# A change to a kernel

A Trainium2 kernel in raw Bass. Each change is traced through the code before it is run; then its result is given, and at the end why.

## The inputs

The reference program's inputs, by name, type and shape:

~~~text
x: float32 [32, 128, 128]
ctx_1024: float32 [32, 128, 128]
L0_xattn_Wg: float32 [128, 8]
L0_xattn_bg: float32 [8]
L0_xattn_W1: float32 [8, 128, 512]
L0_xattn_b1: float32 [8, 512]
L0_xattn_W2: float32 [8, 512, 128]
L0_xattn_b2: float32 [8, 128]
L0_ffn_Wg: float32 [16, 128]
L0_ffn_W1: float32 [16, 128, 128]
L0_ffn_b1: float32 [16, 128]
L0_ffn_W2: float32 [16, 128, 128]
L0_ffn_b2: float32 [16, 128]
L0_ffn_W3: float32 [16, 128, 128]
L0_ffn_b3: float32 [16, 128]
L1_xattn_Wq: float32 [128, 128]
L1_xattn_Wk: float32 [128, 128]
L1_xattn_Wv: float32 [128, 128]
L1_xattn_bv: float32 [128]
L1_xattn_Wo: float32 [128, 128]
L1_xattn_bo: float32 [128]
L1_ffn_ln_gamma: float32 [128]
L1_ffn_ln_beta: float32 [128]
L1_ffn_fc1_q: int32 [128, 512]
L1_ffn_fc1_scales: float32 [1, 512]
L1_ffn_fc1_bias: float32 [512]
L1_ffn_fc2_q: int32 [512, 128]
L1_ffn_fc2_scales: float32 [4, 128]
L1_ffn_fc2_bias: float32 [128]
~~~

## The kernel

This version passes the check below. Parts that the changes do not touch are left out, as marked.

~~~python
import numpy as np
import concourse.bass as bass
from concourse import mybir
from contextlib import ExitStack
F32 = mybir.dt.float32
F32R = mybir.dt.float32r
BF16 = mybir.dt.bfloat16
F16 = mybir.dt.float16
I32 = mybir.dt.int32
U32 = mybir.dt.uint32
ALU = mybir.AluOpType
ACT = mybir.ActivationFunctionType
AX = mybir.AxisListType.X
P = 128
NB = 8
BT = 512
NT = BT // P
TT = NB * NT
NH2 = 2
TH = TT // NH2
BH = NB // NH2
EPS = 1e-5
EA, FA = 8, 512
CA = FA // P
EB = 16
# ... lines 26 to 33 left out
RB = P + EB
NH, HD = 16, 8
HG = 4
SG = NH // HG
MASKED = -1e30
# ... lines 39 to 42 left out
def build(nc, x, ctxT, first, early, c_kv, c_ones, a_w1, a_b1, a_w2, b_w1, b_w3, b_last, b_w2, late, b_b2, c_w, d_fc1, d_fc2, d_scales, out):
    with ExitStack() as ctx:
        def sb(name, shape, dt=F32):
            return ctx.enter_context(nc.sbuf_tensor(name, shape, dt))
        def sem(name):
            return ctx.enter_context(nc.semaphore(name))
        hid_ps = [ctx.enter_context(nc.psum_tensor(f"hid_ps{k}", [P, BT], F32)) for k in range(4)]
        y_ps = [ctx.enter_context(nc.psum_tensor(f"y_ps{k}", [P, BT], F32)) for k in range(2)]
        cb_ps = ctx.enter_context(nc.psum_tensor("cb_ps", [P, BT], F32))
        tr_ps = ctx.enter_context(nc.psum_tensor("tr_ps", [P, BT], F32))
        xt_a = nc.dram_tensor("a_tokens", (TH * P, P), F32, kind="Internal").ap()
        xs_a = nc.dram_tensor("a_slots", (GA * BT, P), F32, kind="Internal").ap()
        ys_a = [nc.dram_tensor(f"a_rows{h}", (GA * BT, P), F32, kind="Internal").ap() for h in range(NH2)]
        xt_b = [nc.dram_tensor(f"b_tokens{h}", (TH * P, RB), F32, kind="Internal").ap() for h in range(NH2)]
        ys_b = [nc.dram_tensor(f"b_rows{h}", (GB * BT, P), F32, kind="Internal").ap() for h in range(NH2)]
        brow = nc.dram_tensor("bias_rows", (3, EA * P), BF16, kind="Internal").ap()
        k_half = nc.dram_tensor("k_halves", (2, NB * P, BT), F32, kind="Internal").ap()
        k_img = nc.dram_tensor("k_strips", (STEPS * P, BT), F32, kind="Internal").ap()
        v_img = nc.dram_tensor("v_rows", (NB * P, VW), F32, kind="Internal").ap()
        nought = nc.dram_tensor("nought", (P, NT * BT), F32, kind="Internal").ap()
        X = sb("X", [P, NB * BT])
# ... lines 64 to 74 left out
        zb = sb("zb", [P, 2, BT])
        sg = sb("sg", [P, 2, BT])
# ... lines 77 to 81 left out
        brows = sb("brows", [P, 8 * BT], BF16)
        rt = sb("rt", [P, 4 * TH * EB])
        ident = sb("ident", [P, P])
        ident16 = sb("ident16", [P, P], BF16)
        before16 = sb("before16", [P, P], BF16)
        ones16 = sb("ones16", [P, P], BF16)
        pick = sb("pick", [P, 3, P], BF16)
        pickcol = sb("pickcol", [P, 3])
        maskq = sb("maskq", [P, P], BF16)
        lower, upper = sb("lower", [P, EA, EA], BF16), sb("upper", [P, EA, EA], BF16)
        firsts = sb("firsts", [P, 2 * EA + GA * NT + 1])
        wga, bga, iot = firsts[:, 0:EA], firsts[:, EA:2 * EA], firsts[:, 2 * EA:]
# ... lines 94 to 96 left out
        reset = sb("reset", [P, TH * EB], BF16)
# ... lines 98 to 118 left out
        def spread(v, *dims):
            return bass.AP(v.tensor, v.offset, [list(v.ap[0])] + [list(d) for d in dims])
# ... lines 121 to 161 left out
        BIASW = EA * P // P
# ... lines 163 to 165 left out
        bias16 = zb[:, 1, 0:2 * BIASW].bitcast(BF16)[:, 0:3 * BIASW].rearrange("p (k w) -> p k w", k=3)
        gates = sb("gates", [P, NH2, 2, TH])
        gap = sb("gap", [P, NH2, TH])
        idx_a = sb("idx_a", [P, NH2, 2, TH], I32)
        idx_b = sb("idx_b", [P, NH2, 2, TH], I32)
        eid_a = sb("eid_a", [P, NH2, GA * NT], I32)
        eid_b = sb("eid_b", [P, NH2, GA * NT], I32)
        idx_sa = sb("idx_sa", [P, GA * NT], I32)
        idx_sb = sb("idx_sb", [P, NH2, GB * NT], I32)
        gsel = sb("gsel", [P, NH2, GB * NT, NG])
        w4 = sb("w4", [P, 3, NT, EG])
        wbs = spread(wide[:, 0, 0, P:P + EB], [RB, TH], [1, EB])
        small = sb("small", [P, 4, GA * NT])
        wtmp = small[:, 2:4].rearrange("p k n -> p (k n)")[:, 0:NT * EG * NG]
        mx8 = raw[:, 1, 0:8 * TH].rearrange("p (t k) -> p t k", t=TH)
        in_first, in_late = sem("in_first"), sem("in_late")
# ... lines 182 to 194 stand in the diff
        cleared = sem("cleared")
        filled_a = sem("filled_a")
        tab_a, tab_b = sem("tab_a"), [sem(f"tab_b{h}") for h in range(NH2)]
        hots, inv_mm, slots_ready = sem("hots"), sem("inv_mm"), sem("slots_ready")
        w_sel, row_a = sem("w_sel"), sem("row_a")
        var_s, rstd_s, xn_a, nb_ready = sem("var_s"), sem("rstd_s"), sem("xn_a"), sem("nb_ready")
# ... lines 201 to 266 left out
        def mm3(dst, wh, wl, xh, xl, start=True, stop=True):
# ... lines 268 to 270 left out
        class Chain:
# ... lines 272 to 276 left out
            def __call__(self, ins):
                ins.then_inc(dve, 1)
                self.n += 1
                self.eng.wait_ge(dve, self.base + self.n)
# ... lines 281 to 285 left out
        NRAW_A = len(raw_src)
        EQ = BT // P
        for src, wh, wl in ((b_w1, bw1h, bw1l), (b_w3, bw3h, bw3l)):
# ... lines 289 to 317 left out
        def tiles_of(q):
            return min(NT, SA - q % GA * NT) if q < QA else min(NT, SB - (q - QA) % GB * NT)
        def landed(q):
            if GA <= q < QA:
                return x_ld[q % 3], sum(16 for m in range(GA, q + 1) if m % 3 == q % 3)
            return x_got[q % 3], sum(16 * tiles_of(m) for m in range(q % 3, q + 1, 3) if not GA <= m < QA and m not in FIRST)
# ... lines 324 to 330 left out
        SPLIT_P = 4
        ctx2 = yg[:].rearrange("p r k v -> p (r k v)")
        HT = BH * BT
        block = ctx.enter_context(nc.Block())
        @block.sync
        def _(sp):
# ... lines 337 to 343 stand in the diff
                    sp.wait_ge(raw_lo[lo_engine(m)], lo_count(m))
                dst = raw_buf(k)[:, 0:raw_src[k][0].shape[1]]
                sp.dma_start(dst if k < NRAW_C else dst.bitcast(I32), raw_src[k][0]).then_inc(in_raw[raw_slot(k)], 16)
            def fill_a(g0, g1):
# ... lines 348 to 363 stand in the diff
            sp.wait_ge(cleared, 1)
            sp.dma_start(brows[6:9, 0:EA * P], brow).then_inc(bias_row, 16)
            sp.wait_ge(x_tile[2], 32)
            for b in range(BH, NB):
                sp.dma_start(X[:, b * BT:(b + 1) * BT].rearrange("p (t d) -> p t d", t=NT),
                             x[b * BT:(b + 1) * BT, :].rearrange("(t p) d -> p t d", p=P)).then_inc(in_x[BH], 16)
            sp.wait_ge(cleared, 2)
            for k in range(4):
                fill_a(k * GA // 4, (k + 1) * GA // 4)
            sp.dma_start(nought.rearrange("p (c d) -> p c d", d=BT), spread(sg[:, 1, :], [0, NT], [1, BT])).then_inc(filled_a, 16)
# ... lines 374 to 380 left out
            def load_ctx(i):
# ... lines 382 to 385 left out
                sp.dma_start(ctx2[:, u:u + BT], ctxT[:, b * BT:(b + 1) * BT]).then_inc(in_ctx[b % BH], 16)
# ... lines 387 to 393 left out
            def lay_k(i):
                b = KVB[i]
                sp.wait_ge(k_st[i % 2], 32 * (i // 2 + 1))
                for r in range(3):
                    dst = k_img[b * SG * P:(b + 1) * SG * P, :].rearrange("(n r) c -> n r c", r=4 * HD)
                    src = k_half[r // 2, b * P:(b + 1) * P, :].rearrange("(n r) c -> n r c", r=HD)
                    sp.dma_start(dst[:, r * HD:(r + 1) * HD, :], src).then_inc(k_done, 16)
# ... lines 401 to 411 left out
            def load_tail():
                sp.wait_ge(b_sum, NB - 1)
                sp.dma_start(scales[:], d_scales.rearrange("p (k n) -> p k n", k=2)).then_inc(in_aside, 16)
                load_raw(NRAW_C)
                load_raw(NRAW_C + 1)
# ... lines 417 to 420 left out
            def store_rows(q):
                if q < QA:
                    sp.wait_ge(a_y, 2 * q + 2)
                    h, g = divmod(q, GA)
                    dst = ys_a[h][g * BT:(g + 1) * BT, :]
                else:
                    sp.wait_ge(b_y, 2 * (q - QA) + 2)
                    h, g = divmod(q - QA, GB)
                    dst = ys_b[h][g * BT:(g + 1) * BT, :]
                sp.dma_start(dst.rearrange("(p j) d -> p (j d)", j=NT), yo[:, q % 2, :]).then_inc(y_st[q % 2], 16)
            sp.wait_ge(slots_ready, 1)
# ... lines 432 to 438 stand in the diff
            sp.dma_start(wkv, c_kv).then_inc(in_late, 16)
            for q in range(QA + QB):
# ... lines 441 to 499 left out
        def _(pool):
            g = nc.gpsimd
            n = 0
            def step(ins):
                nonlocal n
                ins.then_inc(const_step, 1)
                n += 1
                pool.wait_ge(const_step, n)
            g.memset(mhalf[:], -0.5)
            step(g.memset(ident[:], 0.0))
            step(g.affine_select(out=ident[:], in_=ident[:], compare_op=ALU.not_equal, fill=1.0, base=0,
                                 pattern=[[-1, P]], channel_multiplier=1))
            step(g.affine_select(out=less_last, in_=ident[:], compare_op=ALU.not_equal, fill=-1.0, base=1 - P,
                                 pattern=[[0, P]], channel_multiplier=1))
            g.memset(wide[:, :, :, P - 1:P], 1.0)
            step(g.memset(lower[:], 1.0))
            step(g.memset(upper[:], 1.0))
            step(g.affine_select(out=lower[:], in_=lower[:], compare_op=ALU.is_gt, fill=0.0, base=0,
                                 pattern=[[1, EA], [-1, EA]], channel_multiplier=0))
            step(g.affine_select(out=upper[:], in_=upper[:], compare_op=ALU.is_ge, fill=0.0, base=0,
                                 pattern=[[-1, EA], [1, EA]], channel_multiplier=0))
            g.memset(ones16[:], 1.0)
            step(g.memset(before16[:], 1.0))
# ... lines 523 to 535 stand in the diff
                g.tensor_tensor(rstds[:, t0:t0 + NT], vepss[:, t0:t0 + NT], mhalf[:, 0, :], ALU.pow).then_inc(rstd_s, 1)
            def split_low(k):
                _, wh, wl = raw_src[k]
                pool.wait_ge(raw_hi, k + 1)
                g.tensor_tensor(wl, raw_view(k), wh.bitcast(F32), ALU.subtract).then_inc(raw_lo[lo_engine(k)], 1)
            def scatter_a(b, lo=0, hi=2 * NT):
                i = b % BH
                if b == BH and lo == 0:
                    pool.wait_ge(idx_ready, 2)
                    pool.wait_ge(filled_a, 64)
                pool.wait_ge(xn_a, i + 1)
                for jk in range(lo, hi):
                    j, k = divmod(jk, 2)
# ... lines 549 to 556 stand in the diff
                    h = (q - QA) // GB
                    pool.wait_ge(slots_ready, h + 2)
                    pool.wait_ge(tab_b[h], 16)
                if q >= 3:
# ... lines 561 to 567 stand in the diff
                        h, gq = divmod(q - QA, GB)
                        src, rows, w = xt_b[h], idx_sb[:, h, gq * NT + j:gq * NT + j + 1], RB
                    g.indirect_dma_start(xr[:, q % 3, j * RB:j * RB + w], None, src,
                                         bass.IndirectOffsetOnAxis(ap=rows.bitcast(U32), axis=0)
                                         ).then_inc(x_tile[min(j, 2)] if q in FIRST else x_got[q % 3], 16)
# ... lines 573 to 589 left out
            def gather_b(b, lo=0, hi=2 * NT):
# ... lines 591 to 594 left out
                for jk in range(lo, hi):
# ... lines 596 to 600 left out
            def rows_b_landed(h):
                total = [0, 0]
                for q in range(QA + (h + 1) * GB):
# ... lines 604 to 617 stand in the diff
            gather_slots(4)
            gather_slots(5)
            power(6, 7)
# ... lines 621 to 623 left out
            gather_slots(6)
            scatter_a(5, 4, 8)
            gather_slots(7)
            scatter_a(6, 0, 4)
            gather_slots(8)
            scatter_a(6, 4, 8)
            gather_slots(9)
# ... lines 631 to 681 left out
            def mask_keys(s, b):
                pool.wait_ge(c_exp, NT * s + b + 1)
                g.affine_select(out=prob[b], in_=prob[b], compare_op=ALU.is_gt, fill=0.0, base=1,
                                pattern=[[0, HG], [P, P]], channel_multiplier=-(P + 1)).then_inc(c_mask, 1)
# ... lines 686 to 710 left out
        def ln_stats(eng, link, off):
# ... lines 712 to 719 left out
            nc.vector.scalar_tensor_tensor(veps[:, 1, :], veps[:, 0, :], EPS, mv[:, :, 1],
                                           op0=ALU.mult, op1=ALU.add).then_inc(var_ready, 1)
# ... lines 722 to 727 left out
        def _(eng):
# ... lines 729 to 732 left out
            def split_low(k):
                eng.wait_ge(raw_hi, k + 1)
                _, wh, wl = raw_src[k]
                v.tensor_tensor(wl, raw_view(k), wh.bitcast(F32), ALU.subtract).then_inc(raw_lo[lo_engine(k)], 1)
# ... lines 737 to 747 left out
            def tile_bases(E, tmpc):
# ... lines 749 to 752 left out
                tiles, base = (small[:, k, 0:E] for k in range(2))
# ... lines 754 to 757 left out
            def tile_experts(E, h, G, tmpc, eid):
                tiles, base, end, ef = (small[:, k, :] for k in range(4))
# ... lines 760 to 772 left out
            def place_rows(E, sel0, sel1, pp, tmpc, halves):
                excl, base = cb_ps[:, 0:TH * E], small[:, 1, :]
                posf, posi = slot_ints(tmpc)
                p0, p1 = (pp[:, k * TH * E:(k + 1) * TH * E].rearrange("p (t e) -> p t e", e=E) for k in range(2))
                link(v.scalar_tensor_tensor(p0, spread(base, [0, TH], [1, E]), float(P),
                                            excl.rearrange("p (t e) -> p t e", e=E), op0=ALU.mult, op1=ALU.add))
                link(v.tensor_tensor(p1, p0, sel1, ALU.mult))
                link(v.tensor_tensor(p0, p0, sel0, ALU.mult))
                link(v.tensor_reduce(posf, pp[:, 0:2 * TH * E].rearrange("p (t e) -> p t e", e=E), AX, ALU.add))
                link(v.tensor_copy(posi[:, 0], posf))
                if halves:
                    v.tensor_scalar(posi[:, 1], posi[:, 0], P - 1, None, ALU.bitwise_and)
                    link(v.tensor_scalar(posi[:, 2], posi[:, 0], 7, None, ALU.logical_shift_right))
                    v.tensor_copy(lohi16[:, 0:2 * TH], posi[:, 1])
                    link(v.tensor_copy(lohi16[:, 2 * TH:], posi[:, 2]))
# ... lines 788 to 795 left out
            def tile_hots(n, buf):
                hot = buf[:, 0:2 * TH * n].rearrange("p (k n) -> p k n", k=2 * TH)
                link(v.tensor_tensor(hot, spread(io16[:], [0, 2 * TH], [1, n]), spread(lohi16[:, 2 * TH:], [1, 2 * TH], [0, n]),
                                     ALU.is_equal))
                hot4 = buf[:, 0:2 * TH * n].rearrange("p (k t n) -> p k t n", k=2, t=TH)
                v.tensor_tensor(hot4, hot4, spread(id16[:], [0, 2], [1, TH], [0, n]), ALU.mult).then_inc(hots, 1)
            def row_hots(c, buf):
                v.tensor_tensor(buf.rearrange("p (k r) -> p k r", r=P), spread(io16[:], [0, TH], [1, P]),
                                spread(lohi16[:, c * TH:], [1, TH], [0, P]), ALU.is_equal).then_inc(hots, 1)
            def inverted(part, n, dst):
                eng.wait_ge(inv_mm, CH * (part + 1))
                v.tensor_copy(dst, cb_ps[:, 2 * P:2 * P + n]).then_inc(slots_ready, 1)
            lgas = [u.rearrange("p (t e) -> p t e", e=EA) for u in (rt[:, 0:TH * EA], sg[:, 0, 2 * TH * EA:3 * TH * EA])]
            mxa = rt[:, TH * EA:2 * TH * EA].rearrange("p (t e) -> p t e", e=EA)
            ixa = rt[:, 2 * TH * EA:3 * TH * EA].bitcast(U32).rearrange("p (t e) -> p t e", e=EA)
            ixf = rt[:, 3 * TH * EA:3 * TH * EA + 2 * TH].rearrange("p (k t) -> p k t", k=2)
            s0a, s1a = (rt[:, 3 * TH * EA + 2 * TH + k * TH * EA:3 * TH * EA + 2 * TH + (k + 1) * TH * EA]
                        .rearrange("p (t e) -> p t e", e=EA) for k in range(2))
# ... lines 814 to 823 stand in the diff
                    ins = v.max(mxa[:, t, :], lga[:, t, :])
                link(ins)
                v.tensor_tensor(gap[:, h], mxa[:, :, 1], mxa[:, :, 0], ALU.subtract).then_inc(exp_in, 1)
            def find_a(h):
                for t in range(TH):
                    ins = v.max_index(ixa[:, t, :], mxa[:, t, :], lgas[h][:, t, :])
                link(ins)
            def choose_a(h):
                v.tensor_copy(ixf[:, 0], ixa[:, :, 0])
                link(v.tensor_copy(ixf[:, 1], ixa[:, :, 1]))
                v.tensor_tensor(s0a, spread(iotan, [0, TH], [1, EA]), spread(ixf[:, 0], [1, TH], [0, EA]), ALU.is_equal)
                link(v.tensor_tensor(s1a, spread(iotan, [0, TH], [1, EA]), spread(ixf[:, 1], [1, TH], [0, EA]), ALU.is_equal))
                if h:
                    eng.wait_ge(counted, h)
                v.tensor_tensor(m16[:].rearrange("p (t e) -> p t e", e=EA), s0a, s1a, ALU.add).then_inc(chosen, 1)
# ... lines 839 to 843 left out
            def stats(b):
                t0 = (b % BH) * NT
                for t in range(NT):
                    ins = v.bn_stats(st[:, t, :], X[:, b * BT + t * P:b * BT + (t + 1) * P])
                link(ins)
                v.memset(carry[:], 0.0)
                for t in range(NT):
                    ins = v.bn_aggr(mvs[:, t0 + t, :], st[:, t, :])
                link(ins)
                v.tensor_scalar_add(vepss[:, t0:t0 + NT], mvs[:, t0:t0 + NT, 1], EPS).then_inc(var_s, 1)
            def apply_rows(b, dst, pitch):
                for t in range(NT):
                    tt = (b % BH) * NT + t
                    ins = v.tensor_scalar(dst[:, t * pitch:t * pitch + P - 1], X[:, b * BT + t * P:b * BT + (t + 1) * P - 1],
                                          mvs[:, tt, 0:1], rstds[:, tt:tt + 1], ALU.subtract, ALU.mult)
                return ins
            def apply_a(b):
                i = b % BH
                eng.wait_ge(rstd_s, b + 1)
                eng.wait_ge(tab_a, 16 * BH)
                apply_rows(b, wide[:, i].rearrange("p t d -> p (t d)"), RB).then_inc(xn_a, 1)
            def shifts(b, n=1):
                t0 = (b % BH) * NT
# ... lines 867 to 876 stand in the diff
            link(v.tensor_copy(bias16[:, 1], biasq[:, 0]))
# ... lines 878 to 909 stand in the diff
            def combine_a(b, k):
                h, i = divmod(b, BH)
                if k == 0:
                    eng.wait_ge(y_ld[b % 2], 16 * 2 * NT * (b // 2 + 1))
                for j in range(NT):
                    t = i * NT + j
                    xs = X[:, b * BT + j * P:b * BT + (j + 1) * P]
                    ins = v.scalar_tensor_tensor(xs, yg[:, b % 2, k, j * P:(j + 1) * P], gates[:, h, k, t:t + 1], xs,
                                                 op0=ALU.mult, op1=ALU.add)
                ins.then_inc(a_sum, 1)
                eng.wait_ge(a_sum, 2 * b + k + 1)
            def combine_b(b):
                eng.wait_ge(y_ld[b % 2], 16 * 2 * NT * (NB // 2 + b // 2 + 1))
                xs = X[:, b * BT:(b + 1) * BT]
                link(v.tensor_tensor(xs, xs, yg[:, b % 2, 0], ALU.add))
                v.tensor_tensor(xs, xs, yg[:, b % 2, 1], ALU.add).then_inc(b_sum, 1)
# ... lines 926 to 976 left out
            def add_b2(b):
                eng.wait_ge(b2_done, b + 1)
                xs = X[:, b * BT:(b + 1) * BT]
                v.tensor_tensor(xs, xs, cb_ps[:], ALU.add).then_inc(b2_sum, 1)
                eng.wait_ge(b2_sum, b + 1)
            def x_low_first(q, k):
                eng.wait_ge(s_xh, slots_done(q, k))
                js = slice(PIECES[k][0] * P, PIECES[k][1] * P)
                v.tensor_tensor(xTl[:, q % 2, js], tr_ps[:, js], xTh[:, q % 2, js].bitcast(F32), ALU.subtract).then_inc(s_xl, 1)
                if q >= QA:
# ... lines 987 to 993 left out
                    v.tensor_reduce(w4[:, q % 3, j0:j1, :].rearrange("p j e -> p (j e)"),
                                    wtmp[:, j0 * n:j1 * n].rearrange("p (n g) -> p n g", g=NG), AX, ALU.add).then_inc(w_sel, 1)
                    eng.wait_ge(w_sel, weights_done(q, k))
            def x_low(q):
# ... lines 998 to 1003 left out
                v.tensor_tensor(xTl[:, q % 2, :], tr_ps[:], xTh[:, q % 2, :].bitcast(F32), ALU.subtract).then_inc(s_xl, 1)
# ... lines 1005 to 1059 left out
            for n in range(NA):
# ... lines 1061 to 1075 left out
                for i in range(NB):
# ... lines 1077 to 1079 left out
                    if n == VAT[i] + 1:
# ... lines 1081 to 1083 left out
                        dst = v_out.rearrange("p (n d) -> p n d", d=HD + 1)[:, :, 0:HD]
# ... lines 1085 to 1189 left out
            def normalise(s):
# ... lines 1191 to 1195 left out
                dst = spread(att[:, (s // SG) % 2, (s % SG) * HG * HD:], [P, NT], [HD, HG], [1, HD])
# ... lines 1197 to 1212 left out
            for tau in range(-3, STEPS + 3):
# ... lines 1214 to 1244 left out
                if tau % SG == 2:
                    b = (tau + 6) // SG
                    if 1 <= b < NB:
                        eng.wait_ge(xTh_ready, C0 + b + 1)
                        v.tensor_tensor(xTl[:, b % 2, :], tr_ps[:], xTh[:, b % 2, :].bitcast(F32),
                                        ALU.subtract).then_inc(xTl_ready, 1)
# ... lines 1251 to 1253 left out
                if tau % SG == 3:
                    b = (tau - 7) // SG
                    if 0 <= b < NB - 1:
                        eng.wait_ge(back_done, C0 + b + 2)
                        xs = X[:, b * BT:(b + 1) * BT]
                        v.tensor_tensor(xs, xs, tr_ps[:], ALU.add).then_inc(x_updated, 1)
                        eng.wait_ge(x_updated, C0 + b + 2)
                    b = (tau + 5) // SG
                    if 0 <= b < NB:
                        eng.wait_ge(c_qh, b + 1)
                        v.tensor_tensor(headl, y_ps[1][:], headh.bitcast(F32), ALU.subtract).then_inc(c_ql, 1)
                if tau == 24:
                    eng.wait_ge(in_aside, 32)
                    for k in (NRAW_C, NRAW_C + 1):
                        eng.wait_ge(in_raw[raw_slot(k)], raw_landed(k))
                        slot = raw[:, k % 2, :]
                        v.scalar_tensor_tensor(slot, slot.bitcast(I32), -128.0, scales[:, k - NRAW_C, :],
                                               op0=ALU.add, op1=ALU.mult).then_inc(c_folds, 1)
                if tau == 25:
# ... lines 1273 to 1276 left out
                    v.tensor_tensor(b1d[:], b1d[:], cb_ps[:, 0:CD], ALU.add).then_inc(c_folds, 1)
# ... lines 1278 to 1286 left out
            def low_x(b):
                eng.wait_ge(xTh_ready, NB + b + 1)
                v.tensor_tensor(xTl[:, b % 2, :], tr_ps[:], xTh[:, b % 2, :].bitcast(F32), ALU.subtract).then_inc(xTl_ready, 1)
# ... lines 1290 to 1296 left out
            def low_d(b, c):
                eng.wait_ge(d_hh, CD * b + c + 1)
                v.tensor_tensor(dl[:, c, :], dhf[:, c % 2, :], dh[:, c, :].bitcast(F32), ALU.subtract).then_inc(d_hl, 1)
            def write_back(b):
                eng.wait_ge(back_done, NB + 2 + b)
                xs = X[:, (b % NB) * BT:(b % NB + 1) * BT]
                v.tensor_tensor(xs, xs, cb_ps[:], ALU.add).then_inc(x_updated, 1)
# ... lines 1304 to 1321 left out
        def _(eng):
# ... lines 1323 to 1328 left out
            def exps(h):
                eng.wait_ge(exp_in, h + 1)
                a.activation(gap[:, h], gap[:, h], ACT.Exp).then_inc(exp_done, 1)
            def load_x(b):
                a.dma_start(X[:, b * BT:(b + 1) * BT].rearrange("p (t d) -> p t d", t=NT),
                            x[b * BT:(b + 1) * BT, :].rearrange("(t p) d -> p t d", p=P)).then_inc(in_x[min(b, BH)], 16)
            def normal_rows(b, lo, hi, w):
                i = b % BH
                for t in range(lo, hi):
# ... lines 1338 to 1347 left out
            def unfold(k):
                eng.wait_ge(fold_mm, k + 1)
                a.activation(fold_buf(k)[0:P - 1, :], hid_ps[k % 4][0:P - 1, :], ACT.Copy).then_inc(folded, 1)
                eng.wait_ge(folded, k + 1)
# ... lines 1352 to 1366 stand in the diff
                if q >= 2 and k == 0:
                    if q - 1 <= QA:
                        eng.wait_ge(a_up, (first_a + [NA])[q - 1])
                    else:
                        eng.wait_ge(b_up, first_b[q - 1 - QA])
                js = slice(PIECES[k][0] * P, PIECES[k][1] * P)
                a.activation(xTh[:, q % 2, js], tr_ps[:, js], ACT.Copy).then_inc(s_xh, 1)
            def x_high(q):
# ... lines 1375 to 1380 left out
                a.activation(xTh[:, q % 2, :], tr_ps[:], ACT.Copy).then_inc(s_xh, 1)
            def relu(n):
# ... lines 1383 to 1385 left out
                a.activation(zb[:, n % 2, :], hid_ps[n % 2][:], ACT.Relu).then_inc(a_relu, 1)
# ... lines 1387 to 1392 left out
            def background(h, T):
                for i in range(BH):
# ... lines 1395 to 1409 left out
                    if T == LOG[h][i]:
                        eng.wait_ge(r_logits, b + 1)
                        a.activation(rt[:, i * NT * EB:(i + 1) * NT * EB], cb_ps[:, 0:NT * EB], ACT.Copy).then_inc(r_scores, 1)
                if T == SGM[h]:
                    eng.wait_ge(r_scores, BH * (h + 1))
                    a.activation(rt[:, 0:TH * EB], rt[:, 0:TH * EB], ACT.Sigmoid).then_inc(r_sgm, 1)
# ... lines 1416 to 1460 left out
            def gate(m):
# ... lines 1462 to 1464 left out
                a.activation(sg[:, m % 2, :], hid_ps[0][:], ACT.Silu).then_inc(b_sg, 1)
# ... lines 1466 to 1473 left out
            for m in range(NBT):
# ... lines 1475 to 1487 left out
                if T in B2A:
# ... lines 1489 to 1492 left out
                    a.activation(combT, cb_ps[0:EB, :], ACT.Copy).then_inc(b2_comb, 1)
# ... lines 1494 to 1497 left out
                elif T == 32:
                    eng.wait_ge(xT_done, C0 + 1)
                    a.activation(xTh[:, 0, :], tr_ps[:], ACT.Copy).then_inc(xTh_ready, 1)
# ... lines 1501 to 1511 left out
            for tau in range(-3, STEPS + 3):
# ... lines 1513 to 1520 left out
                if 0 <= tau - 1 < STEPS:
# ... lines 1522 to 1524 left out
                    a.activation(osb, y_ps[0][:], ACT.Copy).then_inc(c_osb, 1)
# ... lines 1526 to 1533 left out
                if tau % SG == 1:
                    b = (tau - 5) // SG
                    if 0 <= b < NB:
                        eng.wait_ge(c_ot, b + 1)
                        a.activation(ah, tr_ps[:], ACT.Copy).then_inc(c_ah, 1)
                if tau % SG == 2:
                    b = (tau + 6) // SG
                    if 1 <= b < NB:
                        eng.wait_ge(xT_done, C0 + b + 1)
                        a.activation(xTh[:, b % 2, :], tr_ps[:], ACT.Copy).then_inc(xTh_ready, 1)
                    b = (tau - 6) // SG
                    if 0 <= b < NB:
                        eng.wait_ge(c_wo, b + 1)
                        a.activation(accT[:, b % 2, :], y_ps[1][:], ACT.Identity, bias=bo[:, 0:1]).then_inc(acc_ready, 1)
# ... lines 1548 to 1551 left out
                if tau % SG == 3:
                    b = (tau + 5) // SG
                    if 0 <= b < NB:
                        eng.wait_ge(c_pq, b + 1)
                        a.activation(headh, y_ps[1][:], ACT.Copy).then_inc(c_qh, 1)
            def high_x(b):
                eng.wait_ge(xT_done, NB + b + 1)
                a.activation(xTh[:, b % 2, :], tr_ps[:], ACT.Copy).then_inc(xTh_ready, 1)
# ... lines 1560 to 1569 left out
            def halve(b):
                eng.wait_ge(d_down, CD * (b + 1))
                a.activation(accT[:, b % 2, :], y_ps[b % 2][:], ACT.Identity, bias=b2h[:, 0:1], scale=0.5).then_inc(acc_ready, 1)
# ... lines 1573 to 1584 left out
        def _(eng):
            t = nc.tensor
            eng.sem_inc(back_done, 1)
            def fwd():
                for k in range(NT):
                    ins = t.transpose(tr_ps[:, k * P:(k + 1) * P], xnt[:, k * P:(k + 1) * P], ident[:])
                ins.then_inc(xT_done, 1)
            def back(p):
# ... lines 1593 to 1608 stand in the diff
                    t.matmul(cb_ps[:, c + s * E:c + TH * E], ones16[:], m16[:, 0:(TH - s) * E], start=False, stop=s == TH - 1)
                c += TH * E
                for s in range(TH):
                    ins = t.matmul(cb_ps[:, c:c + E], ones16[:], m16[:, s * E:(s + 1) * E], start=s == 0, stop=s == TH - 1)
                ins.then_inc(counted, 1)
            eng.wait_ge(in_first, 16)
            eng.wait_ge(consts, 1)
# ... lines 1616 to 1623 left out
            def fold(k):
                eng.wait_ge(in_raw[raw_slot(k)], raw_landed(k))
                if k >= 4:
# ... lines 1627 to 1641 stand in the diff
                t.load(regs[q % 3], eid[0:1, h, g * NT:(g + 1) * NT])
                return [t.snap(r, min_val=0, max_val=top) for r in regs[q % 3]]
            def slots_T_first(q, k):
# ... lines 1645 to 1648 left out
                for j in range(j0, j1):
                    ins = t.transpose(tr_ps[:, j * P:(j + 1) * P], xr[:, q % 3, j * RB:j * RB + P], ident[:])
# ... lines 1651 to 1680 left out
            def down_a(n):
# ... lines 1682 to 1690 left out
                t.matmul(y[:, c0:c0 + P], pick[:, 2, :], brows[:, bass.ds(e * P, P)], start=False, stop=True).then_inc(a_down, 1)
            def background(h, T):
                for i in range(BH):
                    b = h * BH + i
                    if T == FWD[h][i]:
# ... lines 1696 to 1698 left out
                        else:
                            eng.wait_ge(slots_ready, 1)
                            eng.wait_ge(idx_ready, NH2 + h)
# ... lines 1702 to 1704 left out
                        for k in range(NT):
                            ks = slice(k * P, (k + 1) * P)
                            ins = t.transpose(cb_ps[:, ks], wide[:, i, k, 0:P], ident[:])
                        ins.then_inc(r_fwd, 1)
                    if T == LOG[h][i]:
                        eng.wait_ge(r_xTf, b + 1)
                        for k in range(NT):
                            ins = t.matmul(cb_ps[:, k * EB:(k + 1) * EB], raw[:, 1, k * P:(k + 1) * P], wgb[:], start=True, stop=True)
                        ins.then_inc(r_logits, 1)
                if T == PRE[h]:
                    eng.wait_ge(chosen, NH2 + h + 1)
# ... lines 1716 to 1718 left out
                    if T == INV[h] + c // 2:
                        inverse(h + 1, c, GB * NT, yg[:, c // 2].rearrange("p k v -> p (k v)").bitcast(F16), rt[:].bitcast(F16))
# ... lines 1721 to 1727 stand in the diff
            up_a(1)
            slots_T_first(0, 2)
# ... lines 1730 to 1736 stand in the diff
                    down_a(n)
                if n + 2 < NA:
                    up_a(n + 2)
# ... lines 1740 to 1748 left out
                for i in range(NB):
                    b, u = KVB[i], i % 4 * BT
                    if n == KAT[i]:
                        if i >= 2:
                            eng.wait_ge(in_ctx[b % BH], 16 * (b // BH + 2))
# ... lines 1754 to 1758 left out
                        t.matmul(cb_ps[:], wkv[:, 0:P], ctx2[:, u:u + BT], start=True, stop=True).then_inc(kv_mm, 1)
# ... lines 1760 to 2080 left out
~~~

## The check

Each version is built for the chip and then run in the instruction-level simulator with its race detector on. The run must end, and the outputs must be finite and agree with the reference within bounds. A version can fail by a data race, a semaphore race, a deadlock, NaN or inf, wrong values, a read of memory that it has not written, or a refusal by the build. The simulator fills memory that was never written with NaN and refuses most reads of bytes that still belong to an earlier tile.

## Change 1, to the kernel above

~~~diff
--- before.py
+++ after.py
@@ -182,13 +182,14 @@
         in_ctx, in_x = [sem(f"in_ctx{k}") for k in range(BH + 1)], [sem(f"in_x{k}") for k in range(BH + 1)]
         in_raw = [sem(f"in_raw{k}") for k in range(4)]
         in_aside = sem("in_aside")
-        consts, const_step = sem("consts"), sem("const_step")
+        consts, picks, const_step = sem("consts"), sem("picks"), sem("const_step")
         raw_hi, raw_lo = sem("raw_hi"), [sem(f"raw_lo{k}") for k in range(2)]
         in_last, fold_mm, folded = sem("in_last"), sem("fold_mm"), sem("folded")
         b_folded = sem("b_folded")
         bias_row = sem("bias_row")
         biased = sem("biased")
         in_w2a, in_w2b = sem("in_w2a"), sem("in_w2b")
+        logits_part = sem("logits_part")
         logits_a, exp_in, exp_done = sem("logits_a"), sem("exp_in"), sem("exp_done")
         chosen, counted, idx_ready, eid_ready = sem("chosen"), sem("counted"), sem("idx_ready"), sem("eid_ready")
         dve = sem("dve")
@@ -337,7 +338,6 @@
             sp.dma_start(firsts[:], first).then_inc(in_first, 16)
             for b in range(BH):
                 sp.dma_start(X[:, HT + b * BT:HT + (b + 1) * BT], ctxT[:, b * BT:(b + 1) * BT]).then_inc(in_ctx[b], 16)
-            sp.dma_start(zb[:, 0, 0:BIASW + P], early).then_inc(in_aside, 16)
             def load_raw(k):
                 last = [m for m in range(k) if raw_slot(m) == raw_slot(k)][-1:] if k >= NRAW_A else []
                 for m in last:
@@ -348,16 +348,19 @@
                 src = spread(sg[:, 1, :], [0, (g1 - g0) * NT], [1, P])
                 rows = xs_a[g0 * BT:g1 * BT, :]
                 sp.dma_start(rows.rearrange("(p j) d -> p j d", p=P), src).then_inc(filled_a, 16)
-            for k in range(NRAW_A):
+            for k in range(2):
+                load_raw(k)
+            sp.dma_start(zb[:, 0, 0:BIASW + P], early).then_inc(in_aside, 16)
+            for k in range(2, NRAW_A):
                 load_raw(k)
             sp.dma_start(staged[P - 1:P, NRAW_A * BT:(NRAW_A + EA) * BT], a_b1).then_inc(in_last, 16)
+            for b in range(BH, NB):
+                c = (b - BH) * BT
+                sp.dma_start(ctx2[:, c:c + BT], ctxT[:, HT + c:HT + c + BT]).then_inc(in_ctx[BH], 16)
             sp.wait_ge(bias_row, 1)
             sp.dma_start(brow.rearrange("k (p j) -> p k j", p=P), bias16).then_inc(bias_row, 16)
             for e in range(0, EA, 2):
                 sp.dma_start(w2a[:, e * FA:(e + 2) * FA], a_w2[:, e * FA:(e + 2) * FA]).then_inc(in_w2a, 16)
-            for b in range(BH, NB):
-                c = (b - BH) * BT
-                sp.dma_start(ctx2[:, c:c + BT], ctxT[:, HT + c:HT + c + BT]).then_inc(in_ctx[BH], 16)
             sp.dma_start(lates[:], late).then_inc(in_late, 16)
             sp.dma_start(b2b[:], b_b2).then_inc(in_late, 16)
             sp.wait_ge(bias_row, 17)
@@ -432,7 +435,7 @@
             load_raw(NRAW_A)
             load_raw(NRAW_A + 1)
             sp.dma_start(w2b, b_w2).then_inc(in_w2b, 16)
-            sp.wait_ge(logits_a, NH2)
+            sp.wait_ge(logits_a, 1)
             for i in (2, 3):
                 load_ctx(i)
             sp.wait_ge(filled_a, 80)
@@ -523,13 +526,6 @@
             step(g.affine_select(out=before16[:], in_=before16[:], compare_op=ALU.is_gt, fill=0.0, base=0,
                                  pattern=[[1, P]], channel_multiplier=-1))
             g.memset(veps[:], 1.0).then_inc(consts, 1)
-            g.memset(brows[:].bitcast(F32), 0.0).then_inc(cleared, 1)
-            step(g.memset(reset[:], 1.0))
-            g.memset(reset[:].rearrange("p (t e) -> p t e", e=EB)[:, :, 0:1], 0.0)
-            step(g.memset(maskq[:], 0.0))
-            step(g.affine_select(out=maskq[:], in_=maskq[:], compare_op=ALU.is_gt, fill=MASKED, base=0,
-                                 pattern=[[-1, P]], channel_multiplier=1))
-            g.memset(maskq[0:1, 0:1], 0.0).then_inc(consts, 1)
             def power(b, count):
                 t0 = (b % BH) * NT
                 pool.wait_ge(var_s, count)
@@ -549,8 +545,8 @@
                     t = i * NT + j
                     g.indirect_dma_start(xs_a, bass.IndirectOffsetOnAxis(ap=idx_a[:, 1, k, t:t + 1].bitcast(U32), axis=0),
                                          wide[:, i, j, 0:P], None).then_inc(scat, 16)
-            def gather_slots(q):
-                if q == 0:
+            def gather_slots(q, lo=0, hi=NT):
+                if q == 0 and lo == 0:
                     pool.wait_ge(slots_ready, 1)
                     pool.wait_ge(tab_a, 16 * BH)
                 if q >= QA and (q - QA) % GB == 0:
@@ -561,7 +557,7 @@
                     pool.wait_ge(s_xT, groups_done(q - 3))
                 if q - 3 >= QA:
                     pool.wait_ge(w_sel, weights_done(q - 3))
-                for j in range(tiles_of(q)):
+                for j in range(lo, min(hi, tiles_of(q))):
                     if q < GA:
                         src, rows, w = xt_a, idx_sa[:, q * NT + j:q * NT + j + 1], P
                     else:
@@ -604,14 +600,25 @@
                     total[q % 2] += 16
                 for s in range(2):
                     pool.wait_ge(y_st[s], total[s])
-            g.memset(sg[:, 1, :], 0.0).then_inc(cleared, 1)
             power(0, 1)
             power(1, 2)
-            for k in range(SPLIT_P):
-                split_low(k)
             power(2, 3)
+            g.memset(brows[:].bitcast(F32), 0.0).then_inc(cleared, 1)
+            step(g.memset(reset[:], 1.0))
+            g.memset(reset[:].rearrange("p (t e) -> p t e", e=EB)[:, :, 0:1], 0.0)
+            step(g.memset(maskq[:], 0.0))
+            step(g.affine_select(out=maskq[:], in_=maskq[:], compare_op=ALU.is_gt, fill=MASKED, base=0,
+                                 pattern=[[-1, P]], channel_multiplier=1))
+            g.memset(maskq[0:1, 0:1], 0.0).then_inc(consts, 1)
+            g.memset(sg[:, 1, :], 0.0).then_inc(cleared, 1)
             power(3, 4)
-            for q in range(4):
+            split_low(0)
+            split_low(1)
+            gather_slots(0, 0, 2)
+            split_low(2)
+            split_low(3)
+            gather_slots(0, 2, NT)
+            for q in range(1, 4):
                 gather_slots(q)
             power(4, 5)
             power(5, 6)
@@ -814,10 +821,26 @@
             ppa = sg[:, 0, 0:2 * TH * EA]
             tmp0, tmpa = zb[:, 0, :], xnt[:]
             def biased_a(h):
-                eng.wait_ge(logits_a, h + 1)
+                eng.wait_ge(logits_a, h)
                 lgp = y_ps[h][:, 0:TH * EA].rearrange("p (t e) -> p t e", e=EA)
                 v.tensor_tensor(lgas[h], lgp, spread(bga[:], [0, TH], [1, EA]), ALU.add).then_inc(biased, 1)
-                eng.wait_ge(biased, h + 1)
+                eng.wait_ge(biased, h + 2)
+            def biased_part(k):
+                eng.wait_ge(logits_part, k + 1)
+                ts = slice(k * (TH // 2), (k + 1) * (TH // 2))
+                lgp = (y_ps[0], tr_ps)[k][:, 0:TH * EA].rearrange("p (t e) -> p t e", e=EA)
+                v.tensor_tensor(lgas[0][:, ts], lgp[:, ts], spread(bga[:], [0, TH // 2], [1, EA]), ALU.add).then_inc(biased, 1)
+                eng.wait_ge(biased, k + 1)
+            def best_part(k):
+                for t in range(k * (TH // 2), (k + 1) * (TH // 2)):
+                    ins = v.max(mxa[:, t, :], lgas[0][:, t, :])
+                link(ins)
+            def find_part(k):
+                for t in range(k * (TH // 2), (k + 1) * (TH // 2)):
+                    ins = v.max_index(ixa[:, t, :], mxa[:, t, :], lgas[0][:, t, :])
+                link(ins)
+            def gap_of(h):
+                v.tensor_tensor(gap[:, h], mxa[:, :, 1], mxa[:, :, 0], ALU.subtract).then_inc(exp_in, 1)
             def best_a(h):
                 lga = lgas[h]
                 for t in range(TH):
@@ -867,10 +890,20 @@
                 tiles = slice(t0, t0 + n * NT)
                 v.scalar_tensor_tensor(nbias[:, tiles], mvs[:, tiles, 0], -1.0, rstds[:, tiles],
                                        op0=ALU.mult, op1=ALU.mult).then_inc(nb_ready, 1)
-            eng.wait_ge(in_x[0], 16)
-            stats(0)
+            eng.wait_ge(const_step, 2)
+            v.tensor_copy(ident16[:], ident[:])
+            link(v.tensor_reduce(pickcol[:], ident[:, 0:9].rearrange("p (s k) -> p s k", s=3), AX, ALU.add))
+            v.tensor_copy(pick[:], spread(pickcol[:], [1, 3], [0, P])).then_inc(picks, 1)
+            for b in range(3):
+                eng.wait_ge(in_x[b], 16)
+                stats(b)
+            eng.wait_ge(in_first, 16)
+            biased_part(0)
+            best_part(0)
+            find_part(0)
+            eng.wait_ge(rstd_s, 2)
+            shifts(0, 2)
             eng.wait_ge(in_aside, 16)
-            eng.wait_ge(in_first, 16)
             v.tensor_copy(io16[:], io128)
             link(v.tensor_copy(bias16[:, 0], biasr[:]))
             link(v.tensor_tensor(biasq[:, 0], biasr[:], bias16[:, 0], ALU.subtract))
@@ -878,32 +911,24 @@
             link(v.tensor_tensor(biasq[:, 1], biasq[:, 0], bias16[:, 1], ALU.subtract))
             v.tensor_copy(bias16[:, 2], biasq[:, 1]).then_inc(bias_row, 1)
             v.tensor_scalar(id16[:], iotan[:, 0:TH], float(P), rowid, ALU.mult, ALU.add)
-            eng.wait_ge(in_x[1], 16)
-            stats(1)
-            biased_a(0)
-            best_a(0)
-            find_a(0)
+            biased_part(1)
+            best_part(1)
+            gap_of(0)
+            find_part(1)
             choose_a(0)
-            for b in range(2, BH):
-                eng.wait_ge(in_x[b], 16)
-                stats(b)
-            eng.wait_ge(rstd_s, 2)
-            shifts(0, 2)
+            eng.wait_ge(in_x[3], 16)
+            stats(3)
             eng.wait_ge(counted, 1)
             tile_bases(EA, tmp0)
-            place_rows(EA, s0a, s1a, ppa, tmp0, True)
             eng.wait_ge(rstd_s, BH)
             shifts(2, 2)
+            place_rows(EA, s0a, s1a, ppa, tmp0, True)
             tile_hots(GA * NT, yo[:].rearrange("p k v -> p (k v)").bitcast(F16))
             row_hots(0, flat(xr[:])[:, 0:TH * P // 2].bitcast(F16))
             row_hots(1, raw[:].rearrange("p k v -> p (k v)").bitcast(F16))
             row_index(0, tmp0, idx_a)
             inverted(0, GA * NT, idx_sa[:])
             tile_experts(EA, 0, GA, tmp0, eid_a)
-            eng.wait_ge(consts, 1)
-            link(v.tensor_copy(ident16[:], ident[:]))
-            link(v.tensor_reduce(pickcol[:], ident[:, 0:9].rearrange("p (s k) -> p s k", s=3), AX, ALU.add))
-            v.tensor_copy(pick[:], spread(pickcol[:], [1, 3], [0, P])).then_inc(consts, 1)
             for k in range(SPLIT_P, NRAW_A):
                 split_low(k)
             biased_a(1)
@@ -1352,15 +1377,15 @@
                 if k == 0:
                     eng.wait_ge(in_last, 16)
                 split_high(k)
-            for k in range(EA // 2):
-                unfold(k)
             eng.wait_ge(nb_ready, 1)
             table_a(0)
             table_a(1)
+            for k in range(3):
+                unfold(k)
             eng.wait_ge(nb_ready, 2)
             table_a(2)
             table_a(3)
-            for k in range(EA // 2, EA):
+            for k in range(3, EA):
                 unfold(k)
             def x_high_first(q, k):
                 eng.wait_ge(s_xT, slots_done(q, k))
@@ -1593,16 +1618,20 @@
                 for k in range(NT):
                     ins = t.transpose(tr_ps[:, k * P:(k + 1) * P], accT[:, p, k * P:(k + 1) * P], ident[:])
                 ins.then_inc(back_done, 1)
-            def logits(h):
-                for k in range(TH):
+            def logits(h, lo=0, hi=TH):
+                for k in range(lo, hi):
                     if h == 0 and k % NT == 0:
                         eng.wait_ge(in_ctx[k // NT], 16)
                     if h and k == 0:
                         eng.wait_ge(in_ctx[BH], 16 * BH)
                     c = k * EA
                     src = ctx2 if h else X[:, HT:]
-                    ins = t.matmul(y_ps[h][:, c:c + EA], src[:, k * P:(k + 1) * P], wga[:], start=True, stop=True)
-                ins.then_inc(logits_a, 1)
+                    dst = y_ps[1] if h else (y_ps[0], tr_ps)[k // (TH // 2)]
+                    ins = t.matmul(dst[:, c:c + EA], src[:, k * P:(k + 1) * P], wga[:], start=True, stop=True)
+                    if h == 0 and (k + 1) % (TH // 2) == 0:
+                        ins.then_inc(logits_part, 1)
+                if h and hi == TH:
+                    ins.then_inc(logits_a, 1)
             def prefix(E, c):
                 t.matmul(cb_ps[:, c:c + TH * E], before16[:], m16[:, 0:TH * E], start=True, stop=False)
                 for s in range(1, TH):
@@ -1627,15 +1656,19 @@
                     eng.wait_ge(folded, k - 3)
                 t.matmul(hid_ps[k % 4][:], less_last, raw_buf(k), start=True, stop=True).then_inc(fold_mm, 1)
             logits(0)
-            for k in range(EA // 2):
+            for k in range(3):
                 fold(k)
             eng.wait_ge(chosen, 1)
             prefix(EA, 0)
-            for k in range(EA // 2, EA):
+            fold(3)
+            logits(1, 0, 8)
+            for k in range(4, EA):
                 fold(k)
             for c in range(CH):
                 inverse(0, c, GA * NT, flat((xr[:], raw[:])[c // 2]).bitcast(F16), flat(yo[:]).bitcast(F16))
-            logits(1)
+                if c == 1:
+                    logits(1, 8, 12)
+            logits(1, 12, TH)
             regs = [[t.alloc_register(f"expert{s}_{j}") for j in range(NT)] for s in range(3)]
             def experts(eid, ready, h, g, q, top):
                 eng.wait_ge(eid_ready, ready)
@@ -1721,7 +1754,8 @@
             slots_T_first(0, 0)
             eng.wait_ge(raw_lo[0], EA - SPLIT_P)
             eng.wait_ge(raw_lo[1], SPLIT_P)
-            eng.wait_ge(consts, 3)
+            eng.wait_ge(consts, 2)
+            eng.wait_ge(picks, 1)
             eng.wait_ge(bias_row, 33)
             up_a(0)
             slots_T_first(0, 1)
@@ -1730,7 +1764,7 @@
             turn_a(0)
             eng.wait_ge(in_w2a, 16 * (EA // 2))
             eng.wait_ge(in_late, 32)
-            eng.wait_ge(biased, NH2)
+            eng.wait_ge(biased, NH2 + 1)
             for n in range(NA):
                 h, T = divmod(n, SA)
                 if n == SA - 1:
~~~

### Trace

1. Hunks in order.
- Semaphores `picks` and `logits_part` are added.
- On sp, `early` (into `zb[:,0]`) moves behind `load_raw(0..1)`. The `ctx2` loads (`in_ctx[BH]`) move ahead of the `bias_row` wait. The `logits_a` wait becomes 1.
- On Pool, the memsets of `brows`, `reset` and `maskq` move behind `power(2,3)`, `sg[:,1]` follows them, and `split_low(0..3)` is interleaved with a split `gather_slots(0)`.
- On Vector, `biased_part`, `best_part`, `find_part` and `gap_of` are added. The identity copies come first, `stats(3)` later, and `shifts(2,2)` precedes `place_rows`.
- On Scalar, `table_a(0..1)` precedes `unfold(0..2)`, and `unfold(3..7)` comes last.
- On Tensor, `logits(0)` goes to `y_ps[0]` and `tr_ps`, `logits(1)` is cut into 0-8, 8-12 and 12-16, and the fold split is 3/1/4. The waits become `consts` 2, `picks` 1 and `biased` 3.

2. Counts. `TH` = 16, so `TH // 2` = 8. In `logits(0)`, k = 7 and k = 15 satisfy `(k + 1) % 8 == 0`, so `logits_part` reaches 1 then 2. `biased_part(0)` waits for 1 and `biased_part(1)` for 2. `logits(1,0,8)` and `(1,8,12)` fail `hi == TH`, so only the last call increments `logits_a`, to 1. `biased_a(1)` waits for `logits_a` 1, which matches, and so does the wait on sp. `biased` goes 1, 2, then 3 from `biased_a(1)`, which waits for `h + 2` = 3. Tensor's `NH2 + 1` is also 3. The counts agree.

3. Do the two halves of `logits(0)` collide in PSUM? k = 0..7 write `y_ps[0]` columns 0-63, and k = 8..15 write `tr_ps` columns 64-127. The slice `ts` = 8:16 of `tr_ps` reads exactly columns 64-127. Vector reads `y_ps[0]` while Tensor writes `tr_ps`, a different tensor; two engines on one bank and quadrant would be the error the Trainium skill describes. After `logits_part` 2, Tensor moves on to `hid_ps`, `cb_ps` and `y_ps[1]`. The next write of `tr_ps` is `slots_T_first(0,0)`, which consumes gathered rows. That gather waits for `slots_ready` 1, which Vector raises in `inverted(0, ...)`, after `biased_part(1)` has waited for its own `biased`. `down_a` reaches `y_ps[0]` only after `biased` 3. Both banks are closed.

4. Is `logits(1,0,8)` too early? It needs `in_ctx[BH]` 64; those four loads now precede sp's first `bias_row` wait, so they do not depend on Vector. The k == 0 wait covers all 2048 columns for the later pieces too. `y_ps[1]` has no earlier reader shown. The piece after c == 1 writes `y_ps[1]` while the inverse results are read from `cb_ps`, another bank. The body of `inverse` is left out.

5. `consts` now has Pool as its only incrementer: 1 at `veps`, 2 at `maskq`. The vector increment became `picks`, after `pick`; the unlinked `ident16` copy stands ahead of it on the same strict FIFO. For `ident`, `const_step` is 1 after the memset and 2 after its `affine_select`; Vector waits for 2. `pickcol` is linked before `pick` reads it.

6. The removed Vector wait `consts, 1` covered `ident` and `veps`. Does anything else order `veps`? Pool writes it before every `power`, and Vector waits for `rstd_s` 2 and then 4. `reset` is followed by a `step` wait and then `power(3,4)`, so `rstd_s` 4 covers it as well. `lower` and `upper` precede `power(0,1)`, ahead of `rstd_s` 2.

7. Operands before first use on Vector. `biased_part` reads `bga` and `choose_a` reads `iotan`, both under the moved `in_first` wait. `io16` and `biasr` are read only after `in_aside` 16. `tmp0` overwrites `zb[:,0]` in `tile_bases`, after those reads and the linked waits that stand behind them. `best_part(1)` is linked before `gap_of(0)` reads all of `mxa`, and `find_part(1)` before `choose_a(0)` reads `ixa`.

8. Could the engines wait in a ring? Vector runs `stats(0..2)`, so Pool passes `power(2,3)` and clears `brows`, which sp needs at `cleared` 1. Vector needs `rstd_s` 2, already given, and raises `nb_ready` 1. Scalar then makes tables 0 and 1 and unfolds 0..2; folds 0..2 on Tensor wait only for `in_raw`. Vector gets both logits parts, raises `chosen`, runs `stats(3)`, and waits for `counted`. Tensor gives `prefix` before fold 3. Pool's `power(3,4)` needs `var_s` 4, then raises `rstd_s` 4, and `shifts(2,2)` gives `nb_ready` 2. Scalar makes tables 2 and 3 and unfolds 3. Fold 7 waits for `folded` 4, which is that unfold. Tensor reaches `inverse`, whose hots Vector makes without waiting for a fold. No ring there.

9. Pool's tail. `split_low(0)` and `(1)` need `raw_hi` 2, from unfolds 0 and 1, since `split_high(k)` sits in the body of `unfold`. `gather_slots(0, 0, 2)` needs `slots_ready` and all four tables. `split_low(3)` needs `raw_hi` 4, from `unfold(3)`, which waits for no gather. The second half then raises `x_tile[2]` to 32, so sp goes on. `range(lo, min(hi, tiles_of(q)))` gives j = 0,1 then 2,3: four gathers as before.

10. `split_low(0..3)` used to precede the `power` that raised `rstd_s` to 4, so it was ordered ahead of `tile_hots` and `row_hots`, which write `yo`, `xr` and `raw`. That order is gone. Do its operands lie there? Vector's own `split_low(4..7)` runs after all those writes, so their staging is outside them. `a_b1` lands in `staged` columns from `NRAW_A * BT`, which points to one run of slots for all eight. The definitions of `staged` and `raw_view` are left out, so for 0..3 this stays a residual risk, not a finding.

11. The moved `sg[:,1]` memset meets sp's `cleared` 2. Vector's `ppa` and `lgas[1]` lie in `sg[:,0]`, so they do not touch it. The `x` loads over `X[:, HT:]` still wait for `x_tile[2]` 32, long after `logits(0)` has read it.

12. Weighing: counts, banks and waiting order close on the printed lines. The riskiest new access is the `tr_ps` half of the logits, closed by `pool.wait_ge(slots_ready, 1)` ahead of the gather that `slots_T_first` needs. The open place is the later `split_low(0..3)`, resting on unseen layout. The forecast is a pass.

Verdict before the run: it passes the check (chance of passing: 77 in 100).

### Result

The version passed the check. It also gave the right result on a Trainium2 chip.

## Why change 1 passed

A near version failed with a data race:

~~~text
PsumBankConflict: PSUM bank conflict (core 0): DVE READ(y_ps0) and the earlier PE WRITE(y_ps0) both use PSUM bank 4, partitions 0-31, and nothing orders them: the earlier instruction is PE instruction #12 and engine DVE is only synchronized with PE instructions through #8.
Prior Instruction I-7319 :  PE Matmult out=[dt.float32@y_ps0_set+88:[[512, 128], [1, 8]]] in=[dt.float32@firsts_set:[[57, 128], [1, 8]], dt.float32@X_set+3456:[[4096, 128], [1, 128]]] start_tensor_calc=True stop_tensor_calc=True tile_size=(128, 128) tile_position=(0, 0) 
[cut]
~~~

From that version to this one:

~~~diff
--- before.py
+++ after.py
@@ -829,5 +829,5 @@
                 eng.wait_ge(logits_part, k + 1)
                 ts = slice(k * (TH // 2), (k + 1) * (TH // 2))
-                lgp = y_ps[0][:, 0:TH * EA].rearrange("p (t e) -> p t e", e=EA)
+                lgp = (y_ps[0], tr_ps)[k][:, 0:TH * EA].rearrange("p (t e) -> p t e", e=EA)
                 v.tensor_tensor(lgas[0][:, ts], lgp[:, ts], spread(bga[:], [0, TH // 2], [1, EA]), ALU.add).then_inc(biased, 1)
                 eng.wait_ge(biased, k + 1)
@@ -1627,5 +1627,6 @@
                     c = k * EA
                     src = ctx2 if h else X[:, HT:]
-                    ins = t.matmul(y_ps[h][:, c:c + EA], src[:, k * P:(k + 1) * P], wga[:], start=True, stop=True)
+                    dst = y_ps[1] if h else (y_ps[0], tr_ps)[k // (TH // 2)]
+                    ins = t.matmul(dst[:, c:c + EA], src[:, k * P:(k + 1) * P], wga[:], start=True, stop=True)
                     if h == 0 and (k + 1) % (TH // 2) == 0:
                         ins.then_inc(logits_part, 1)
~~~

The riskiest spot is that Vector begins on the first half of the logits while Tensor still computes the second. `logits_part` reaches 1 on the matmul with k = 7, so `biased_part(0)` reads PSUM while k = 8..15 are issued. What keeps this right is `dst = y_ps[1] if h else (y_ps[0], tr_ps)[k // (TH // 2)]`, matched by `lgp = (y_ps[0], tr_ps)[k][...]`: the second half goes to another PSUM tensor.

The near version wrote both halves to `y_ps[0]`. Its message names a DVE READ of `y_ps0` and a PE WRITE at `y_ps0_set+88`. Column 88 is 11 × `EA`, and the source `X_set+3456` is 2048 + 11 × 128, so this is k = 11. It is PE instruction #12, while DVE was synchronized only through #8, which matches k = 7.

The deciding rule comes from the message and the Trainium skill alike: two engines on one bank and quadrant collide even at disjoint columns.

Reuse of `tr_ps` is also ordered: `slots_T_first(0, 0)` needs rows whose gather waits for `slots_ready`, which Vector raises after `biased_part(1)`.

The trace in hindsight. The forecast was right. Step 3 decided it: it names the two banks, the collision rule and the reuse of `tr_ps`, and the near version's message confirms exactly that hazard. 

Step 10 left the later `split_low(0..3)` open because the definitions of `staged` and `raw_view` are left out, and its "one run of slots for all eight" is a guess; the run reports no race there. Step 4 rested partly on the unprinted body of `inverse`, and the pass settles that too. Step 9's `x_tile[2]` count assumes that q = 0 is in `FIRST`, which is not printed.

To carry over. When a matmul batch is split so that a Vector read of one part overlaps the writes of the next, check that the parts lie in different PSUM banks, since disjoint columns do not help, and that the borrowed bank's next writer is ordered behind the read.
